# Sorted edge-count stage: one-hot construction shared between the Vector and Scalar engines, and the reuse order of the Scalar engine's distance buffer

A Trainium2 kernel in raw Bass, reviewed for correctness before it was run.

## The reference

~~~python
import numpy as np
import jax
import jax.numpy as jnp
def _softmax(x, axis=-1):
    return jax.nn.softmax(x, axis=axis)
def _gelu(x):
    return jax.nn.gelu(x, approximate=True)
def _silu(x):
    return jax.nn.silu(x)
def _sigmoid(x):
    return jax.nn.sigmoid(x)
def _layernorm(x, axis=-1, eps=1e-05):
    m = jnp.mean(x, axis=axis, keepdims=True)
    v = jnp.var(x, axis=axis, keepdims=True)
    return (x - m) / jnp.sqrt(v + eps)
def _scatter_add(tgt, idx, src, axis=0):
    return tgt.at[idx].add(src)
def _segment_sum(src, seg, n):
    return jax.ops.segment_sum(src, seg, n)
kernel_name = 'mk_gnn_resnorm_d2_gnn_r8_84562c'
def setup_inputs(seed: int=0):
    np.random.seed(seed)
    _w = jnp.asarray
    def _rec_inputs():
        import jax
        import jax.numpy as jnp
        _gk = jax.random.key(seed)
        x = -6.415e-05 + 1 * jax.random.normal(jax.random.fold_in(_gk, 1), (1250, 512), jnp.float32)
        _s = jax.random.randint(jax.random.fold_in(_gk, 2), (20000,), 0, 1250, jnp.int32)
        _d = jax.random.randint(jax.random.fold_in(_gk, 3), (20000,), 0, 1250, jnp.int32)
        _loop = jnp.arange(1250, dtype=jnp.int32)
        src = jnp.concatenate([_s, _d, _loop])
        dst = jnp.concatenate([_d, _s, _loop])
        _o = jnp.argsort(dst, stable=True)
        src = src[_o]
        dst = dst[_o]
        return (x, src, dst)
    x, src, dst = _rec_inputs()
    def _L0_gnn_setup():
        import jax, jax.numpy as jnp
        import numpy as np
        NEG_SLOPE = 0.2
        HEADS = 8
        def gat_conv(x, src, dst, W, att_src, att_dst, bias, heads, out_ch):
            N = x.shape[0]
            h = (x @ W).reshape(N, heads, out_ch)
            a_src = jnp.einsum('nhc,hc->nh', h, att_src)
            a_dst = jnp.einsum('nhc,hc->nh', h, att_dst)
            e = jax.nn.leaky_relu(a_src[src] + a_dst[dst], NEG_SLOPE)
            m = jax.ops.segment_max(e, dst, num_segments=N)
            m = jnp.where(jnp.isfinite(m), m, jnp.zeros_like(m))
            ex = jnp.exp(e - m[dst])
            s = jax.ops.segment_sum(ex, dst, num_segments=N)
            alpha = ex / (s[dst] + 1e-16)
            msg = h[src] * alpha[:, :, None]
            out = jax.ops.segment_sum(msg, dst, num_segments=N)
            return out.reshape(N, heads * out_ch) + bias
        key = jax.random.key(seed)
        ks = jax.random.split(key, 12)
        N, F_in, nhid, heads, ncls, E = (2500, 512, 128, HEADS, 64, 25000)
        x = jax.random.normal(ks[0], (N, F_in), dtype=jnp.float32)
        edge_index = jax.random.randint(ks[1], (2, E), 0, N, dtype=jnp.int32)
        def lin(k, fi, fo):
            return jax.random.normal(k, (fi, fo), dtype=jnp.float32) / np.sqrt(fi)
        W1 = lin(ks[2], F_in, heads * nhid)
        att_src1 = jax.random.normal(ks[3], (heads, nhid), dtype=jnp.float32) / np.sqrt(nhid)
        att_dst1 = jax.random.normal(ks[4], (heads, nhid), dtype=jnp.float32) / np.sqrt(nhid)
        b1 = jnp.zeros((heads * nhid,), dtype=jnp.float32)
        W2 = lin(ks[5], heads * nhid, heads * ncls)
        att_src2 = jax.random.normal(ks[6], (heads, ncls), dtype=jnp.float32) / np.sqrt(ncls)
        att_dst2 = jax.random.normal(ks[7], (heads, ncls), dtype=jnp.float32) / np.sqrt(ncls)
        b2 = jnp.zeros((heads * ncls,), dtype=jnp.float32)
        return {'x': x, 'edge_index': edge_index, 'W1': W1, 'att_src1': att_src1, 'att_dst1': att_dst1, 'b1': b1, 'W2': W2, 'att_src2': att_src2, 'att_dst2': att_dst2, 'b2': b2}
    _L0_gnn_all = _L0_gnn_setup()
    _L0_gnn_in = {k: v for k, v in _L0_gnn_all.items() if k in ('W1', 'att_src1', 'att_dst1', 'b1', 'W2', 'att_src2', 'att_dst2', 'b2')}
    del _L0_gnn_all
    def _L1_gnn_setup():
        import jax, jax.numpy as jnp
        import numpy as np
        D = 512
        H = 8
        DH = D // H
        F = 256
        L = 2
        N = 2500
        E = 40000
        EPS = 1e-05
        def _xavier(key, shape):
            fan_out, fan_in = (shape[-2], shape[-1])
            lim = float(np.sqrt(6.0 / (fan_in + fan_out)))
            return jax.random.uniform(key, shape, jnp.float32, -lim, lim)
        def _batchnorm(x, g, b):
            mu = jnp.mean(x, axis=0)
            var = jnp.mean(jnp.square(x - mu), axis=0)
            return (x - mu) * jax.lax.rsqrt(var + EPS) * g + b
        def _layernorm(x, g, b):
            mu = jnp.mean(x, axis=-1, keepdims=True)
            var = jnp.mean(jnp.square(x - mu), axis=-1, keepdims=True)
            return (x - mu) * jax.lax.rsqrt(var + EPS) * g + b
        key = jax.random.key(seed)
        ks = jax.random.split(key, 12)
        src = jax.random.normal(ks[0], (N, D), jnp.float32)
        edge_index = jax.random.randint(ks[1], (2, E), 0, N)
        return {'src': src, 'edge_index': edge_index, 'Wq': _xavier(ks[2], (L, D, D)), 'bq': jnp.zeros((L, D), jnp.float32), 'Wk': _xavier(ks[3], (L, D, D)), 'Wv': _xavier(ks[4], (L, D, D)), 'Wo': _xavier(ks[5], (L, D, D)), 'bo': jnp.zeros((L, D), jnp.float32), 'W1': _xavier(ks[6], (L, F, D)), 'b1': jnp.zeros((L, F), jnp.float32), 'W2': _xavier(ks[7], (L, D, F)), 'b2': jnp.zeros((L, D), jnp.float32), 'g1': jnp.ones((L, D), jnp.float32), 'beta1': jnp.zeros((L, D), jnp.float32), 'g2': jnp.ones((L, D), jnp.float32), 'beta2': jnp.zeros((L, D), jnp.float32), 'ln_g': jnp.ones((D,), jnp.float32), 'ln_b': jnp.zeros((D,), jnp.float32)}
    _L1_gnn_all = _L1_gnn_setup()
    _L1_gnn_in = {k: v for k, v in _L1_gnn_all.items() if k in ('Wq', 'bq', 'Wk', 'Wv', 'Wo', 'bo', 'W1', 'b1', 'W2', 'b2', 'g1', 'beta1', 'g2', 'beta2', 'ln_g', 'ln_b')}
    del _L1_gnn_all
    return {'x': x, 'src': src, 'dst': dst, 'L0_gnn_W1': _L0_gnn_in['W1'], 'L0_gnn_att_src1': _L0_gnn_in['att_src1'], 'L0_gnn_att_dst1': _L0_gnn_in['att_dst1'], 'L0_gnn_b1': _L0_gnn_in['b1'], 'L0_gnn_W2': _L0_gnn_in['W2'], 'L0_gnn_att_src2': _L0_gnn_in['att_src2'], 'L0_gnn_att_dst2': _L0_gnn_in['att_dst2'], 'L0_gnn_b2': _L0_gnn_in['b2'], 'L1_gnn_Wq': _L1_gnn_in['Wq'], 'L1_gnn_bq': _L1_gnn_in['bq'], 'L1_gnn_Wk': _L1_gnn_in['Wk'], 'L1_gnn_Wv': _L1_gnn_in['Wv'], 'L1_gnn_Wo': _L1_gnn_in['Wo'], 'L1_gnn_bo': _L1_gnn_in['bo'], 'L1_gnn_W1': _L1_gnn_in['W1'], 'L1_gnn_b1': _L1_gnn_in['b1'], 'L1_gnn_W2': _L1_gnn_in['W2'], 'L1_gnn_b2': _L1_gnn_in['b2'], 'L1_gnn_g1': _L1_gnn_in['g1'], 'L1_gnn_beta1': _L1_gnn_in['beta1'], 'L1_gnn_g2': _L1_gnn_in['g2'], 'L1_gnn_beta2': _L1_gnn_in['beta2'], 'L1_gnn_ln_g': _L1_gnn_in['ln_g'], 'L1_gnn_ln_b': _L1_gnn_in['ln_b']}
def reference(x, src, dst, L0_gnn_W1, L0_gnn_att_src1, L0_gnn_att_dst1, L0_gnn_b1, L0_gnn_W2, L0_gnn_att_src2, L0_gnn_att_dst2, L0_gnn_b2, L1_gnn_Wq, L1_gnn_bq, L1_gnn_Wk, L1_gnn_Wv, L1_gnn_Wo, L1_gnn_bo, L1_gnn_W1, L1_gnn_b1, L1_gnn_W2, L1_gnn_b2, L1_gnn_g1, L1_gnn_beta1, L1_gnn_g2, L1_gnn_beta2, L1_gnn_ln_g, L1_gnn_ln_b):
    import jax
    import jax.numpy as jnp
    def _L0_gnn_ref(x, edge_index, W1, att_src1, att_dst1, b1, W2, att_src2, att_dst2, b2):
        import jax, jax.numpy as jnp
        import numpy as np
        NEG_SLOPE = 0.2
        HEADS = 8
        def gat_conv(x, src, dst, W, att_src, att_dst, bias, heads, out_ch):
            N = x.shape[0]
            h = (x @ W).reshape(N, heads, out_ch)
            a_src = jnp.einsum('nhc,hc->nh', h, att_src)
            a_dst = jnp.einsum('nhc,hc->nh', h, att_dst)
            e = jax.nn.leaky_relu(a_src[src] + a_dst[dst], NEG_SLOPE)
            m = jax.ops.segment_max(e, dst, num_segments=N)
            m = jnp.where(jnp.isfinite(m), m, jnp.zeros_like(m))
            ex = jnp.exp(e - m[dst])
            s = jax.ops.segment_sum(ex, dst, num_segments=N)
            alpha = ex / (s[dst] + 1e-16)
            msg = h[src] * alpha[:, :, None]
            out = jax.ops.segment_sum(msg, dst, num_segments=N)
            return out.reshape(N, heads * out_ch) + bias
        N = x.shape[0]
        nhid = att_src1.shape[1]
        ncls = att_src2.shape[1]
        loop = jnp.arange(N, dtype=edge_index.dtype)
        src = jnp.concatenate([edge_index[0], loop])
        dst = jnp.concatenate([edge_index[1], loop])
        h = gat_conv(x, src, dst, W1, att_src1, att_dst1, b1, HEADS, nhid)
        h = jax.nn.relu(h)
        out = gat_conv(h, src, dst, W2, att_src2, att_dst2, b2, HEADS, ncls)
        return jax.nn.log_softmax(out, axis=1)
    def _L1_gnn_ref(src, edge_index, Wq, bq, Wk, Wv, Wo, bo, W1, b1, W2, b2, g1, beta1, g2, beta2, ln_g, ln_b):
        import jax, jax.numpy as jnp
        import numpy as np
        D = 512
        H = 8
        DH = D // H
        F = 256
        L = 2
        N = 2500
        E = 40000
        EPS = 1e-05
        def _xavier(key, shape):
            fan_out, fan_in = (shape[-2], shape[-1])
            lim = float(np.sqrt(6.0 / (fan_in + fan_out)))
            return jax.random.uniform(key, shape, jnp.float32, -lim, lim)
        def _batchnorm(x, g, b):
            mu = jnp.mean(x, axis=0)
            var = jnp.mean(jnp.square(x - mu), axis=0)
            return (x - mu) * jax.lax.rsqrt(var + EPS) * g + b
        def _layernorm(x, g, b):
            mu = jnp.mean(x, axis=-1, keepdims=True)
            var = jnp.mean(jnp.square(x - mu), axis=-1, keepdims=True)
            return (x - mu) * jax.lax.rsqrt(var + EPS) * g + b
        n = src.shape[0]
        scaling = float(DH) ** (-0.5)
        tgt = edge_index[1]
        srcidx = edge_index[0]
        x = src
        for l in range(L):
            q = ((x @ Wq[l].T + bq[l]) * scaling).reshape(n, H, DH)
            k = (x @ Wk[l].T).reshape(n, H, DH)
            v = (x @ Wv[l].T).reshape(n, H, DH)
            scores = jnp.einsum('ehd,ehd->eh', q[tgt], k[srcidx])
            m = jax.ops.segment_max(scores, tgt, num_segments=n)
            p = jnp.exp(scores - m[tgt])
            s = jax.ops.segment_sum(p, tgt, num_segments=n)
            w = p / (s[tgt] + 1e-16)
            agg = jax.ops.segment_sum(w[:, :, None] * v[srcidx], tgt, num_segments=n)
            attn = agg.reshape(n, D) @ Wo[l].T + bo[l]
            x = _batchnorm(x + attn, g1[l], beta1[l])
            ff = jax.nn.relu(x @ W1[l].T + b1[l]) @ W2[l].T + b2[l]
            x = _batchnorm(x + ff, g2[l], beta2[l])
        return _layernorm(x, ln_g, ln_b)
    edge_index = jnp.stack([src, dst])
    x = _layernorm(x + _L0_gnn_ref(x, edge_index, L0_gnn_W1, L0_gnn_att_src1, L0_gnn_att_dst1, L0_gnn_b1, L0_gnn_W2, L0_gnn_att_src2, L0_gnn_att_dst2, L0_gnn_b2), axis=-1)
    x = _layernorm(x + _L1_gnn_ref(x, edge_index, L1_gnn_Wq, L1_gnn_bq, L1_gnn_Wk, L1_gnn_Wv, L1_gnn_Wo, L1_gnn_bo, L1_gnn_W1, L1_gnn_b1, L1_gnn_W2, L1_gnn_b2, L1_gnn_g1, L1_gnn_beta1, L1_gnn_g2, L1_gnn_beta2, L1_gnn_ln_g, L1_gnn_ln_b), axis=-1)
    return x
_drawn_inputs = setup_inputs
def setup_inputs(seed=0):
    import zlib
    import numpy as np
    out = dict(_drawn_inputs(seed))
    spreads = {'L0_gnn_b1': (0.0, 0.1),
     'L0_gnn_b2': (0.0, 0.1),
     'L1_gnn_bq': (0.0, 0.363),
     'L1_gnn_bo': (0.0, 0.8),
     'L1_gnn_b1': (0.0, 0.267),
     'L1_gnn_b2': (0.0, 0.8),
     'L1_gnn_g1': (1.0, 0.2),
     'L1_gnn_beta1': (0.0, 0.1),
     'L1_gnn_g2': (1.0, 0.2),
     'L1_gnn_beta2': (0.0, 0.1),
     'L1_gnn_ln_g': (1.0, 0.2),
     'L1_gnn_ln_b': (0.0, 0.1)}
    factors = {'L0_gnn_att_dst1': 8.0, 'L0_gnn_att_src2': 8.0, 'L0_gnn_att_dst2': 8.0}
    for name, (base, spread) in spreads.items():
        noise = np.random.default_rng([zlib.crc32(name.encode()), seed]).standard_normal(out[name].shape)
        drawn = base * np.exp(spread * noise) if base else spread * noise
        out[name] = jnp.asarray(drawn.astype(out[name].dtype))
    for name, factor in factors.items():
        out[name] = (out[name] * factor).astype(out[name].dtype)
    return out
~~~

## The kernel before

This version failed with a data race:

~~~text
RaceCondition: Single-core race (core 0)
WRITE(distance_cs) without proper synchronization with prior op READ(distance_cs) which is Activation instruction #7, but this WRITE is only synchronized with Activation instructions through #4.
Prior Instruction I-726 : ACT Activation wait:S[distance_done_cs]>=4 out=[dt.bfloat16@offset_hot_cs_set+2250:[[12000, 125], [1, 250]]] in=[dt.bfloat16@distance_cs_set:[[2000, 125], [1, 250]], dt.float32@ones_set:[[1, 125], [1, 1]], -1, 0] func=ActivationFunctionType.Relu  update:S[act_made_cs]++1
Current Instruction I-730 : ACT Activation out=[dt.bfloat16@distance_cs_set:[[2000, 125], [1, 250]]] in=[dt.float16@node_row_set:[[1250, 125], [1, 250]], dt.float32@minus_offsets_set+24:[[356, 125], [1, 1]], 1, 0] func=ActivationFunctionType.Abs  update:S[distance_done_cs]++1
~~~

Parts that the change does not touch are left out, as marked.

~~~python
import itertools
import math
from contextlib import ExitStack, contextmanager
import concourse.bass as bass
from concourse import mybir
ALU = mybir.AluOpType
ACT = mybir.ActivationFunctionType
AX_X = mybir.AxisListType.X
F32 = mybir.dt.float32
F32R = mybir.dt.float32r
F16 = mybir.dt.float16
BF16 = mybir.dt.bfloat16
I32 = mybir.dt.int32
BANK = 512
NEG_SLOPE = 0.2
GAIN = 1 / NEG_SLOPE
EPS = 1e-5
TINY = 1e-16
NO_EDGE = -1e30
FLOOR = -1e29
LEAST_COUNT = 2.0 ** -64
EXP_LN = "natural_log_exp_and_others"
# ... lines 23 to 56 left out
    if last.live():
        eng.wait_ge(sems[step.slot], (last.turn + 1) * (16 * dmas))
class Unit:
    def __init__(self, head, tile, heads, tiles):
        self.head, self.tile, self.heads, self.tiles = head, tile, heads, tiles
    def shift(self, d):
        v = self.tile + d
        return Unit(self.head + v // self.tiles, v % self.tiles, self.heads, self.tiles)
    def live(self):
        return not isinstance(self.head, int) or 0 <= self.head < self.heads
    def number(self):
        return self.head * self.tiles + self.tile
    def starts(self, head):
        return isinstance(self.head, int) and self.head == head and self.tile == 0
def run_units(eng, heads, tiles, emit):
    for t in range(tiles):
        emit(Unit(0, t, heads, tiles))
    with eng.Fori(1, heads - 1) as h:
        for t in range(tiles):
            emit(Unit(h, t, heads, tiles))
    for h in (heads - 1, heads):
        for t in range(tiles):
            emit(Unit(h, t, heads, tiles))
def wait_unit(eng, sem, unit, ago=0):
    count = unit.number() - ago + 1
    if not isinstance(count, int) or count > 0:
        eng.wait_ge(sem, count)
class Kernel:
    def __init__(self, nc, x, src):
        self.nc = nc
        self.N, self.D = x.shape
        self.P = divisor(self.N)
        self.T = self.N // self.P
        self.H = 8
        self.E = src.shape[0]
        self.chunks = self.E // self.P
        self.chunk_rows = divisor(self.chunks)
        self.ctx = ExitStack()
    def sb(self, name, shape, dt=F32):
        return self.ctx.enter_context(self.nc.sbuf_tensor(name, shape, dt))
    def sem(self, name):
        self.stage_sems.append(self.nc.alloc_semaphore(name))
        return self.stage_sems[-1]
    @contextmanager
    def stage(self, name):
        self.stage_sems = []
        with ExitStack() as buffers:
            yield buffers
        self.nc.clear_and_free_semaphores(self.stage_sems)
        self.nc.all_engine_barrier()
    def first_chunk(self, group):
        middle = self.stride * (2 * group + 1) / (2 * self.cycle)
        return self.pad_left + math.floor(middle - self.reach / 2 + 0.5)
    def dram(self, name, shape, dt=F32):
        return self.nc.dram_tensor(name, shape, dt, kind="Internal").ap()
def stage_edges(k, src, dst):
    nc, P, N = k.nc, k.P, k.N
    rows, parts = k.chunk_rows, k.chunks // k.chunk_rows
    cols = slice(k.pad_left, k.pad_left + k.chunks)
    with k.stage("stage_edges") as ctx:
        ends_int = ctx.enter_context(nc.sbuf_tensor("ends_int", [rows, 2, parts, P], I32))
        ends_f32 = ctx.enter_context(nc.sbuf_tensor("ends_f32", [rows, 2, parts, P], F32))
        part = ctx.enter_context(nc.sbuf_tensor("part", [P, k.chunks], F32))
        key = ctx.enter_context(nc.sbuf_tensor("key", [P, k.chunk_cols], F32))
        group_base = ctx.enter_context(nc.sbuf_tensor("group_base", [P, k.groups], F32))
        ends_loaded = k.sem("ends_loaded")
        ends_cast = k.sem("ends_cast")
        ends_turned = k.sem("ends_turned")
        zeroed = k.sem("zeroed")
        padded = k.sem("padded")
        ident_made = k.sem("ident_made")
        based = k.sem("based")
        cols_saved = k.sem("cols_saved")
        part_step = k.sem("part_step")
        key_done = k.sem("key_done")
        block = ctx.enter_context(nc.Block("edges"))
        @block.sync
        def _(sp):
            for i, ends in enumerate((src, dst)):
                sp.dma_start(ends_int[:, i], ends.rearrange("(a p e) -> p a e", a=parts, p=rows)).then_inc(ends_loaded, 16)
        @block.gpsimd
        def _(pool):
            pool.memset(k.ident[:], 0.0).then_inc(zeroed, 1)
            pool.wait_ge(zeroed, 1)
            pool.affine_select(out=k.ident[:], in_=k.ident[:], compare_op=ALU.not_equal, fill=1.0,
                               base=0, pattern=[[-1, 128]], channel_multiplier=1).then_inc(ident_made, 1)
            pool.iota(group_base[:], [[k.P, k.groups]], base=0, channel_multiplier=0,
                      allow_small_or_imprecise_dtypes=True).then_inc(based, 1)
            pool.iota(k.node_row[:], [[1, N]], base=0, channel_multiplier=0,
                      allow_small_or_imprecise_dtypes=True)
            pool.iota(k.slot_rows[:], [[1, P], [0, k.reach]], base=0, channel_multiplier=0,
                      allow_small_or_imprecise_dtypes=True)
            pool.memset(k.ones[:], 1.0)
        @block.vector
        def _(dve):
            dve.memset(k.end_cols[:], -1.0).then_inc(padded, 1)
            dve.memset(k.offsets[:], -1.0).then_inc(padded, 1)
            dve.memset(key[:], -1.0).then_inc(padded, 1)
            dve.wait_ge(ends_loaded, 32)
            dve.tensor_copy(ends_f32[:], ends_int[:]).then_inc(ends_cast, 1)
            dve.wait_ge(padded, 3)
            for i in range(2):
                dve.wait_ge(ends_turned, i + 1)
                dve.tensor_copy(k.end_cols[:, i, cols], k.psum[0:P, i * BANK:i * BANK + k.chunks]).then_inc(cols_saved, 1)
            dve.wait_ge(cols_saved, 2)
            dve.tensor_scalar(k.minus_targets[:], k.end_cols[:, 1], -1.0, None, ALU.mult)
            dve.tensor_scalar(part[:], k.end_cols[:, 0, cols], float(k.span), None, ALU.is_ge).then_inc(part_step, 1)
            for i in range(2, k.parts):
                dve.wait_ge(part_step, i - 1)
                dve.scalar_tensor_tensor(part[:], k.end_cols[:, 0, cols], float(i * k.span), part[:], ALU.is_ge, ALU.add
                                         ).then_inc(part_step, 1)
            dve.wait_ge(part_step, k.parts - 1)
            dve.scalar_tensor_tensor(key[:, cols], k.end_cols[:, 1, cols], float(k.parts), part[:], ALU.mult, ALU.add
                                     ).then_inc(key_done, 1)
            dve.scalar_tensor_tensor(k.offsets[:, cols], part[:], -float(k.span), k.end_cols[:, 0, cols], ALU.mult, ALU.add)
            dve.tensor_scalar(k.minus_offsets[:, cols], k.end_cols[:, 0, cols], -1.0, None, ALU.mult).then_inc(key_done, 1)
            dve.wait_ge(key_done, 2)
            dve.scalar_tensor_tensor(k.minus_offsets[:, cols], part[:], float(k.span), k.minus_offsets[:, cols], ALU.mult, ALU.add)
            dve.wait_ge(based, 1)
            for m in range(k.cycle):
                at = k.first_chunk(m)
                windows = key[:, at:at + k.stride * (k.groups // k.cycle)].rearrange("p (q c) -> p q c", c=k.stride)[:, :, 0:k.reach]
                base = group_base[:].rearrange("p (q m) -> p q m", m=k.cycle)[:, :, m:m + 1]
                out = k.group_keys[:].rearrange("p (q m) c -> p q m c", m=k.cycle)[:, :, m]
                dve.tensor_tensor(out, windows, base.to_broadcast([P, k.groups // k.cycle, k.reach]), ALU.subtract)
        @block.tensor
        def _(pe):
            pe.wait_ge(ident_made, 1)
            pe.wait_ge(ends_cast, 1)
            for i in range(2):
                for a in range(parts):
                    turned = pe.transpose(k.psum[0:P, i * BANK + a * rows:i * BANK + (a + 1) * rows],
                                          ends_f32[:, i, a], k.ident[0:rows, 0:rows])
                turned.then_inc(ends_turned, 1)
def stage_count_sorted(k, count_blocks):
    nc, P, T, N, E = k.nc, k.P, k.T, k.N, k.E
    G, R, W, RING = k.groups, k.reach, k.span, 48
    per_tile = G // T
    first = [k.first_chunk(g) for g in range(G)]
    fresh = [list(range(first[0], first[0] + R))] + [list(range(first[g - 1] + R, first[g] + R)) for g in range(1, G)]
    by_act = [chunks[len(chunks) - (len(chunks) + 1) // 3:] for chunks in fresh]
    by_dve = [chunks[:len(chunks) - len(act_chunks)] for chunks, act_chunks in zip(fresh, by_act)]
    act_total = list(itertools.accumulate(len(v) for v in by_act))
    dve_total = list(itertools.accumulate(len(v) for v in by_dve))
    most = max(len(v) for v in by_act)
    def last_group(chunk):
        return max(g for g in range(G) if first[g] <= chunk)
    with k.stage("stage_count_sorted") as ctx:
        def sb(what, shape, dt=F32):
            return ctx.enter_context(nc.sbuf_tensor(f"{what}_cs", shape, dt))
        offset_hot = sb("offset_hot", [P, RING, W], BF16)
        distance = sb("distance", [P, 2, most, W], BF16)
        key_hot = sb("key_hot", [P, 2, P, R], BF16)
        counts = sb("counts", [P, 2, per_tile, W])
        group_total, row_total = sb("group_total", [P, G]), sb("row_total", [P, 1])
        dve_made, act_made, distance_done, key_ready, group_done, group_saved, total_step = (
            k.sem(f"{what}_cs") for what in ("dve_made", "act_made", "distance_done", "key_ready", "group_done",
                                             "group_saved", "total_step"))
        stored, loaded = ([k.sem(f"{what}{i}_cs") for i in range(2)] for what in ("stored", "loaded"))
        block = ctx.enter_context(nc.Block("count_sorted"))
        def sums(g):
            at = g % 4 * BANK
            return k.psum[0:P, at:at + W]
        def wait_ring(eng, chunk):
            old = chunk - RING
            if old >= first[0]:
                eng.wait_ge(group_done, last_group(old) + 1)
        @block.sync
        def _(sp):
            def load(t):
                sp.wait_ge(stored[t % 2], 16 * (t // 2 + 1))
                sp.dma_start(k.log_counts[:, t, :], count_blocks[t * per_tile * P:(t + 1) * per_tile * P, :].rearrange(
                    "(d i) j -> d (i j)", i=k.parts)).then_inc(loaded[t % 2], 16)
            for t in range(T):
                sp.wait_ge(group_saved, (t + 1) * per_tile)
                sp.dma_start(count_blocks[t * per_tile * P:(t + 1) * per_tile * P, :].rearrange("(g p) j -> p g j", p=P),
                             counts[:, t % 2]).then_inc(stored[t % 2], 16)
                if t > 0:
                    load(t - 1)
            load(T - 1)
            for i in range(2):
                sp.wait_ge(loaded[i], 16 * (T // 2))
        @block.vector
        def _(dve):
            for g in range(G):
                for c in by_dve[g]:
                    wait_ring(dve, c)
                    dve.tensor_scalar(offset_hot[:, c % RING], k.node_row[0:P, 0:W], k.offsets[:, c:c + 1], None, ALU.is_equal
                                      ).then_inc(dve_made, 1)
                if g >= 2:
                    dve.wait_ge(group_done, g - 1)
                dve.tensor_tensor(key_hot[:, g % 2], k.slot_rows[:], k.group_keys[:, g:g + 1, :].to_broadcast([P, P, R]), ALU.is_equal
                                  ).then_inc(key_ready, 1)
            dve.wait_ge(group_saved, G)
            dve.tensor_reduce(row_total[:], group_total[:], AX_X, ALU.add).then_inc(total_step, 1)
            dve.wait_ge(total_step, 2)
            dve.tensor_copy(k.edges_found[:], k.psum[0:1, 6 * BANK:6 * BANK + 1])
        @block.scalar
        def _(act):
            def distances(g):
                for i, c in enumerate(by_act[g]):
                    act.activation(distance[:, g % 2, i], k.node_row[0:P, 0:W], ACT.Abs, bias=k.minus_offsets[:, c:c + 1]
                                   ).then_inc(distance_done, 1)
            def hots(g):
                act.wait_ge(distance_done, act_total[g])
                for i, c in enumerate(by_act[g]):
                    wait_ring(act, c)
                    act.activation(offset_hot[:, c % RING], distance[:, g % 2, i], ACT.Relu, scale=-1.0, bias=k.ones[0:P, :]
                                   ).then_inc(act_made, 1)
            def save(g):
                t = g // per_tile
                act.wait_ge(group_done, g + 1)
                if g % per_tile == 0 and t >= 2:
                    act.wait_ge(stored[t % 2], 16 * (t // 2))
                act.activation(counts[:, t % 2, g % per_tile], sums(g), ACT.Copy, accum_out=group_total[:, g:g + 1]
                               ).then_inc(group_saved, 1)
            distances(0)
            for g in range(G + 2):
                if g + 1 < G:
                    distances(g + 1)
                if g < G:
                    hots(g)
                if g >= 2:
                    save(g - 2)
        @block.tensor
        def _(pe):
            for g in range(G):
                pe.wait_ge(dve_made, dve_total[g])
                pe.wait_ge(act_made, act_total[g])
                pe.wait_ge(key_ready, g + 1)
                if g >= 4:
                    pe.wait_ge(group_saved, g - 3)
                for r in range(R):
                    product = pe.matmul(sums(g), key_hot[:, g % 2, :, r], offset_hot[:, (first[g] + r) % RING],
                                        start=r == 0, stop=r == R - 1)
                product.then_inc(group_done, 1)
            pe.wait_ge(total_step, 1)
            pe.matmul(k.psum[0:1, 6 * BANK:6 * BANK + 1], row_total[:], k.ones[0:P, 0:1], start=True, stop=True
                      ).then_inc(total_step, 1)
def stage_count_all(k):
    nc, P, T, N = k.nc, k.P, k.T, k.N
    name = "count_all"
    R = divisor(k.chunks, 8)
    groups = k.chunks // R
    batches = [(R * b // 3, R * (b + 1) // 3) for b in range(3)]
    with k.stage("stage_count_all") as ctx:
        src_hot = ctx.enter_context(nc.sbuf_tensor(f"src_hot_{name}", [P, R, N], BF16))
        distance = ctx.enter_context(nc.sbuf_tensor(f"distance_{name}", [P, R, P], F32))
        dst_hot = ctx.enter_context(nc.sbuf_tensor(f"dst_hot_{name}", [P, R, P], BF16))
        src_ready = k.sem(f"src_ready_{name}")
        distance_done = k.sem(f"distance_done_{name}")
        dst_ready = k.sem(f"dst_ready_{name}")
        hot_free = k.sem(f"hot_free_{name}")
        sums_free = k.sem(f"sums_free_{name}")
        block = ctx.enter_context(nc.Block(name))
        def sums(slot, a, n):
            return k.psum[0:P, 3 * BANK * slot + a:3 * BANK * slot + a + n]
        @block.vector
        def _(dve):
            dve.sem_inc(hot_free, R)
            with dve.Fori(0, T) as t:
                with dve.Fori(0, groups) as g:
                    for r in range(R):
                        c = k.pad_left + g * R + r
                        dve.wait_ge(hot_free, (t * groups + g) * R + r + 1)
                        dve.tensor_scalar(src_hot[:, r], k.node_row[0:P, :], k.end_cols[:, 0, bass.ds(c, 1)], None,
                                          ALU.is_equal).then_inc(src_ready, 1)
        @block.tensor
        def _(pe):
            def group(t, slot, g, first, last):
                for r in range(R):
                    pe.wait_ge(src_ready, (t * groups + g) * R + r + 1)
                    pe.wait_ge(dst_ready, (t * groups + g) * R + r + 1)
                    for a, n in pieces(N):
                        product = pe.matmul(sums(slot, a, n), dst_hot[:, r], src_hot[:, r, a:a + n],
                                            start=first and r == 0, stop=last and r == R - 1)
                    product.then_inc(hot_free, 1)
            def tile(t, slot):
                pe.wait_ge(sums_free, t + 1)
                group(t, slot, 0, True, False)
                with pe.Fori(1, groups - 1) as g:
                    group(t, slot, g, False, False)
                group(t, slot, groups - 1, False, True)
            with pe.Fori(0, T // 2) as i:
                tile(i * 2, 0)
                tile(i * 2 + 1, 1)
        @block.scalar
        def _(act):
            act.sem_inc(sums_free, 2)
            def group(t, g):
                done = (t * groups + g) * R
                for b in range(len(batches) + 1):
                    if b < len(batches):
                        lo, hi = batches[b]
                        for r in range(lo, hi):
                            act.activation(distance[:, r], k.node_row[0:P, bass.ds(t * P, P)], ACT.Abs,
                                           bias=k.minus_targets[:, bass.ds(k.pad_left + g * R + r, 1)]).then_inc(distance_done, 1)
                    if b > 0:
                        lo, hi = batches[b - 1]
                        act.wait_ge(distance_done, done + hi)
                        act.wait_ge(hot_free, done + hi)
                        later = b + 1 - len(batches)
                        used = done + batches[later][1] - (R if later < 0 else 0)
                        if not isinstance(used, int) or used > 0:
                            act.wait_ge(dst_ready, used)
                        act.activation(dst_hot[:, lo:hi], distance[:, lo:hi], ACT.Relu, scale=-1.0, bias=k.ones[0:P, :]
                                       ).then_inc(dst_ready, hi - lo)
            def save(t, slot):
                act.wait_ge(hot_free, (t + 1) * groups * R + R)
                act.copy(k.log_counts[:, t, :], sums(slot, 0, N)).then_inc(sums_free, 1)
            def tile(t, slot, first):
                group(t, 0)
                if not first:
                    save(t - 1, 1 - slot)
                with act.Fori(1, groups) as g:
                    group(t, g)
            tile(0, 0, True)
            tile(1, 1, False)
            with act.Fori(1, T // 2) as i:
                tile(i * 2, 0, False)
                tile(i * 2 + 1, 1, False)
            save(T - 1, 1)
def stage_logs(k):
    nc, P, T, N = k.nc, k.P, k.T, k.N
    with k.stage("stage_logs") as ctx:
        logs = ctx.enter_context(nc.sbuf_tensor("logs", [P, 2, N], F32))
        fence = ctx.enter_context(nc.sbuf_tensor("fence", [P, 2, N], F32))
        loop_counts = ctx.enter_context(nc.sbuf_tensor("loop_counts", [P, 2, P], F32))
        loop_logs = ctx.enter_context(nc.sbuf_tensor("loop_logs", [P, 2, P], F32))
        loop_fence = ctx.enter_context(nc.sbuf_tensor("loop_fence", [P, 2, P], F32))
        least = ctx.enter_context(nc.sbuf_tensor("least", [P, 1], F32))
        least_set = k.sem("least_set")
        loops_added = k.sem("loops_added")
        fences_ready = k.sem("fences_ready")
        logs_ready = k.sem("logs_ready")
        tile_done = k.sem("tile_done")
        rows_done = k.sem("rows_done")
        block = ctx.enter_context(nc.Block("logs"))
        def diag(t):
            return k.log_counts[:, t, bass.ds(t * P, P)]
        @block.gpsimd
        def _(pool):
            pool.memset(least[:], LEAST_COUNT).then_inc(least_set, 1)
            pool.sem_inc(tile_done, 2)
            with pool.Fori(0, T // 2) as i:
                for slot in range(2):
                    t = i * 2 + slot
                    pool.wait_ge(tile_done, t + 1)
                    pool.tensor_tensor(loop_counts[:, slot], diag(t), k.ident[0:P, 0:P], ALU.add).then_inc(loops_added, 1)
        @block.scalar
        def _(act):
            act.preload_act_table_set(EXP_LN)
            act.wait_ge(least_set, 1)
            def step(s):
                wait_item(act, rows_done, s, ago=2)
                act.activation(logs[:, s.slot], k.log_counts[:, s.item, :], ACT.Ln, bias=least[:])
                act.wait_ge(tile_done, s.item + 1)
                wait_item(act, loops_added, s)
                act.activation(loop_logs[:, s.slot], loop_counts[:, s.slot], ACT.Ln, bias=least[:]).then_inc(logs_ready, 1)
            run_steps(act, T, 0, step)
        @block.vector
        def _(dve):
            def step(s):
                last = s.back(2)
                if last.live():
                    wait_item(dve, rows_done, last)
                    dve.scalar_tensor_tensor(diag(last.item), loop_logs[:, last.slot], GAIN, loop_fence[:, last.slot],
                                             ALU.mult, ALU.min).then_inc(tile_done, 1)
                if s.live():
                    dve.tensor_scalar(fence[:, s.slot], k.log_counts[:, s.item, :], -0.5, -2 * NO_EDGE, ALU.add, ALU.mult)
                m = s.back(1)
                if m.live():
                    wait_item(dve, fences_ready, m)
                    wait_item(dve, logs_ready, m)
                    block_at = bass.ds(m.item * P, P)
                    dve.tensor_tensor(k.plain_diag[:, m.item, :], logs[:, m.slot, block_at], fence[:, m.slot, block_at], ALU.min)
                    dve.scalar_tensor_tensor(k.log_counts[:, m.item, :], logs[:, m.slot], GAIN, fence[:, m.slot],
                                             ALU.mult, ALU.min).then_inc(rows_done, 1)
                if s.live():
                    wait_item(dve, loops_added, s)
                    dve.tensor_scalar(loop_fence[:, s.slot], loop_counts[:, s.slot], -0.5, -2 * NO_EDGE, ALU.add, ALU.mult
                                      ).then_inc(fences_ready, 1)
            run_steps(dve, T, 2, step)
def stage_gat_project(k, name, rows, row_bias, w, att_src, att_dst, h_sb, a_dst, a_src_rows):
    nc, P, T, N, H = k.nc, k.P, k.T, k.N, k.H
    relu = row_bias is not None
    K = w.shape[0] // 128
    M = w.shape[1]
    CH = M // H
    KB = -(-K // 4)
    MB = M // BANK
    with k.stage("stage_gat_project") as ctx:
        def sb(what, shape, dt=F32):
            return ctx.enter_context(nc.sbuf_tensor(f"{what}_{name}", shape, dt))
        w_f32 = sb("w_f32", [128, K, M])
        w_high = sb("w_high", [128, K, M], F32R)
        w_low = sb("w_low", [128, K, M], F32R)
        att = sb("att", [P, 2, M])
        x_rows = sb("x_rows", [P, 2, K * 128])
        x_high = sb("x_high", [128, 2, K, P], F32R)
        x_low = sb("x_low", [128, 2, K, P], F32R)
# ... lines 458 to 603 left out
def stage_gat_attend(k, name, h_sb, a_dst, a_src_rows, out_rows):
    nc, P, T, N, H = k.nc, k.P, k.T, k.N, k.H
    CH = h_sb.shape[2] // H
    B = T // 2
    HALF = BANK // 2
    with k.stage("stage_gat_attend") as ctx:
        def sb(what, shape, dt=F32):
            return ctx.enter_context(nc.sbuf_tensor(f"{what}_{name}", shape, dt))
# ... lines 612 to 752 left out
def stage_gat_finish(k, gat_rows, bias, x, x_rows, x_cols):
    nc, P, T, N, D = k.nc, k.P, k.T, k.N, k.D
    C = D // 128
    with k.stage("stage_gat_finish") as ctx:
        def sb(what, shape, dt=F32):
            return ctx.enter_context(nc.sbuf_tensor(f"{what}_gf", shape, dt))
# ... lines 759 to 775 left out
        PARTS = 5
# ... lines 777 to 865 left out
def weight_rows(k, ctx, name, weights):
    parts = [(w, o) for w in weights for o in range(w.shape[0] // 128)]
    rows = ctx.enter_context(k.nc.sbuf_tensor(f"w_rows_{name}", [128, len(parts), max(w.shape[1] for w in weights)], F32))
# ... lines 869 to 911 left out
def halves(nc, ctx, name, ins, outs):
    return [ctx.enter_context(nc.sbuf_tensor(f"{name}_{half}", [128, ins, outs], F32R)) for half in ("high", "low")]
# ... lines 914 to 917 left out
def stage_qkv(k, x_cols, wq, wk, wv, bq, q_halves, k_halves, v_rows):
    nc, P, T, N, D, H = k.nc, k.P, k.T, k.N, k.D, k.H
    C, CH = D // 128, D // H
    W, CHUNKS = 2 * P, T // 2
    SCALE = float(CH) ** -0.5
    with k.stage("stage_qkv") as ctx:
        def sb(what, shape, dt=F32):
            return ctx.enter_context(nc.sbuf_tensor(f"{what}_qkv", shape, dt))
# ... lines 926 to 1045 left out
def stage_attend(k, q_halves, k_halves, v_rows, out_cols, loads):
    nc, P, T, N, D, H = k.nc, k.P, k.T, k.N, k.D, k.H
    CH = D // H
    B = T // 2
    U = 2 * T
    HALF = BANK // 2
    with k.stage("stage_attend") as ctx:
        def sb(what, shape, dt=F32):
            return ctx.enter_context(nc.sbuf_tensor(f"{what}_att", shape, dt))
# ... lines 1055 to 1224 left out
def stage_out(k, a_cols, x_cols, w, bo, y, stats):
    nc, P, T, N, D = k.nc, k.P, k.T, k.N, k.D
    C = D // 128
    W, CHUNKS = 2 * P, T // 2
    with k.stage("stage_out") as ctx:
        def sb(what, shape, dt=F32):
            return ctx.enter_context(nc.sbuf_tensor(f"{what}_out", shape, dt))
# ... lines 1232 to 1293 left out
def stage_feed_forward(k, w1, b1, w2, b2, y, stats):
    nc, P, T, N, D = k.nc, k.P, k.T, k.N, k.D
    C, F = D // 128, b1.shape[0] // 128
    W, CHUNKS = 2 * P, T // 2
    with k.stage("stage_feed_forward") as ctx:
        def sb(what, shape, dt=F32):
            return ctx.enter_context(nc.sbuf_tensor(f"{what}_ff", shape, dt))
# ... lines 1301 to 1383 left out
def stage_batch_norm(k, name, gamma, beta, stats, y, x_cols):
    nc, N, D = k.nc, k.N, k.D
    C = D // 128
    with k.stage("stage_batch_norm") as ctx:
        def sb(what, shape, dt=F32):
            return ctx.enter_context(nc.sbuf_tensor(f"{what}_{name}", shape, dt))
# ... lines 1390 to 1433 left out
def stage_final(k, x_cols, ln_g, ln_b, x_rows, out):
    nc, P, T, N, D = k.nc, k.P, k.T, k.N, k.D
    C = D // 128
    with k.stage("stage_final") as ctx:
        def sb(what, shape, dt=F32):
            return ctx.enter_context(nc.sbuf_tensor(f"{what}_fin", shape, dt))
# ... lines 1440 to 1450 left out
        PARTS = 5
# ... lines 1452 to 1527 left out
def build(nc, **a):
    src, dst, x = a["src"], a["dst"], a["x"]
    k = Kernel(nc, x, src)
    P, T, N, D, H = k.P, k.T, k.N, k.D, k.H
    with k.ctx:
        k.psum = k.ctx.enter_context(nc.psum_tensor("banks", [128, 8 * BANK], F32))
# ... lines 1534 to 1538 left out
        k.plain_diag = diag_ctx.enter_context(nc.sbuf_tensor("plain_diag", [P, T, P], F32))
        with ExitStack() as edge_ctx:
# ... lines 1541 to 1548 left out
            k.node_row = edge_ctx.enter_context(nc.sbuf_tensor("node_row", [128, N], F16))
            k.slot_rows = edge_ctx.enter_context(nc.sbuf_tensor("slot_rows", [P, P, k.reach], F16))
            k.group_keys = edge_ctx.enter_context(nc.sbuf_tensor("group_keys", [P, k.groups, k.reach], F16))
            k.minus_targets, k.offsets, k.minus_offsets = (
                edge_ctx.enter_context(nc.sbuf_tensor(what, [P, k.chunk_cols], F32))
                for what in ("minus_targets", "offsets", "minus_offsets"))
            k.end_cols = edge_ctx.enter_context(nc.sbuf_tensor("end_cols", [P, 2, k.chunk_cols], F32))
# ... lines 1556 to 1568 left out
        for name, rows, width, w, att_src, att_dst, row_bias, out_rows in (
                ("gat1", x, hidden, a["L0_gnn_W1"], a["L0_gnn_att_src1"], a["L0_gnn_att_dst1"], None, gat1_rows),
                ("gat2", gat1_rows, classes, a["L0_gnn_W2"], a["L0_gnn_att_src2"], a["L0_gnn_att_dst2"], a["L0_gnn_b1"], gat2_rows)):
            with ExitStack() as gat_ctx:
                h_sb = gat_ctx.enter_context(nc.sbuf_tensor(f"h_{name}", [P, T, width], F32))
                a_dst = gat_ctx.enter_context(nc.sbuf_tensor(f"a_dst_{name}", [P, T, H], F32))
# ... lines 1575 to 1582 left out
        C, F, CH = D // 128, w["W1"].shape[1] // 128, D // H
        q_halves = k.dram("q_halves", [D, 2, N])
        att_cols = k.dram("att_cols", [D, N])
        with nc.Fori(0, w["Wq"].shape[0]) as layer, ExitStack() as ctx:
            Wq, Wk, Wv, Wo, W1, W2 = (w[name][layer] for name in ("Wq", "Wk", "Wv", "Wo", "W1", "W2"))
            k_halves = ctx.enter_context(nc.sbuf_tensor("k_halves", [2 * CH, H, N], F32R))
            v_rows = ctx.enter_context(nc.sbuf_tensor("v_rows", [P, T, D], F32))
# ... lines 1590 to 1597 left out
            y = ctx.enter_context(nc.sbuf_tensor("y", [128, C, N], F32))
            stats = ctx.enter_context(nc.sbuf_tensor("chunk_stats", [128, C, T // 2, 6], F32))
# ... lines 1600 to 1606 left out
INPUTS = ("x", "src", "dst") + tuple(f"L0_gnn_{name}" for name in (
    "W1", "att_src1", "att_dst1", "b1", "W2", "att_src2", "att_dst2", "b2")) + tuple(f"L1_gnn_{name}" for name in (
        "Wq", "bq", "Wk", "Wv", "Wo", "bo", "W1", "b1", "W2", "b2", "g1", "beta1", "g2", "beta2", "ln_g", "ln_b"))
def kernel(**inputs):
# ... lines 1611 to 1615 left out
    for name in INPUTS:
        array = np.ascontiguousarray(inputs[name])
        arrays[f"in_{name}_dram"] = array
        args[name] = nc.dram_tensor(f"in_{name}_dram", array.shape, mybir.dt.from_np(array.dtype), kind="ExternalInput").ap()
    args["out"] = nc.dram_tensor("out_0_dram", inputs["x"].shape, F32, kind="ExternalOutput").ap()
# ... lines 1621 to 1624 left out
~~~

## The change

The stage counts edges per (target, source) block. It sorts chunks of edges into 50 key groups and multiplies a one-hot of the keys by a one-hot of the source offsets on TensorE. One third of the offset one-hots are made on ScalarE as `Relu(1 - |node - offset|)`, through a double-buffered `distance` tile that is filled one group ahead. The change makes `distances(g)` wait until the Relu reads of group `g - 2` have completed before it rewrites that half of the buffer.

~~~diff
--- before.py
+++ after.py
@@ -253,8 +253,10 @@
             dve.tensor_copy(k.edges_found[:], k.psum[0:1, 6 * BANK:6 * BANK + 1])
         @block.scalar
         def _(act):
             def distances(g):
+                if g >= 2:
+                    act.wait_ge(act_made, act_total[g - 2])
                 for i, c in enumerate(by_act[g]):
                     act.activation(distance[:, g % 2, i], k.node_row[0:P, 0:W], ACT.Abs, bias=k.minus_offsets[:, c:c + 1]
                                    ).then_inc(distance_done, 1)
             def hots(g):
~~~

## The check

The check is the build for the chip, then a run in the instruction-level simulator with its race detector on. The run must end, and the outputs must be finite and agree with the reference within bounds. The ways it can end:

A. it passes
B. a data race: two accesses to the same memory (SBUF, PSUM or DRAM) that nothing orders, a PSUM bank conflict among them
C. a semaphore race: a wait that different increments can meet, or an increment or clear that is not ordered with a wait and can change what the wait sees
D. deadlock or hang: instructions wait on each other for ever, whether the build finds the cycle, the simulator stops, or the run times out
E. NaN or inf turns up in an output or on the way
F. wrong values: finite, but they differ from the reference by more than the check allows
G. a read of memory that was never written or still holds another tile's data, or an access out of bounds
H. the build refuses the kernel: no space, an operand or instruction that the hardware rules do not allow, or a check of the builder such as low-precision accumulation
I. the chip stops the program with an error

## The review, before the run

**Sizes.** P=125, N=1250, T=10, W=250, so there are 5 parts, G=50 groups and 41250/125=330 chunks. The old trace fixes the rest. A `distance` row of 2000 gives `most`=4, and a `minus_offsets` row of 356 gives `chunk_cols`. The first ACT chunks are 9 (group 0) and 24 (group 2). All of this fits stride 33, cycle 5, `reach`=13 and `pad_left`=3: `first_chunk(4)` = 26, and 26+330 = 356.

**The changed wait.** `distances(g)` now runs `act.wait_ge(act_made, act_total[g - 2])`. `act_total` is inclusive, so this covers every Relu of group g-2, the last readers of `distance[:, g % 2]`. For g=2 the wait is for 4, the four Relus of `hots(0)`. `distances(2)` is issued after `hots(0)` in ACT program order, so the wait cannot block itself. The reported race is closed. The write-after-write is closed too, because those Relus waited on `distance_done`.

**Ring `offset_hot`.** `wait_ring` waits for `last_group(old) + 1` on `group_done`. The PE had waited on both `dve_made` and `act_made`, so a slot passing between DVE and ACT is ordered. For group g the demand is at most group g-6. ACT's `save` already lags only two groups, so there is no cycle.

**`key_hot`, PSUM, `counts`.**
- `key_hot[g % 2]` is rewritten after `group_done >= g - 1`. Safe.
- Bank `g % 4` is rewritten after `group_saved >= g - 3`. Safe, with no bank conflict.
- `counts[t % 2]` is rewritten after `stored[t % 2]` reaches 16·(t//2). The store of t+2 follows that wait through `group_saved`, so increments of two stores do not mix.
- `loaded` is only waited for at its full 80. Safe.
- `total_step` goes DVE then PE, in a chain. Safe.

**Uninitialised columns.** `stage_edges` pads with `dve.memset(k.end_cols[:], -1.0)`, `dve.memset(k.offsets[:], -1.0)` and a memset of `key`. `minus_targets` is computed from the whole padded `end_cols`. `minus_offsets` is different. Both of its writes go to `k.minus_offsets[:, cols]` with `cols` = 3..332, and no visible line fills columns 0..2 or 333..355.

DVE uses `k.offsets`, which is padded, so chunks 0..2 are harmless there. ACT takes the last third of each group's fresh chunks:
- group 0: fresh 0..12, ACT 9..12, all real columns;
- `first[48]` = 3+floor(314.1) = 317 and `first[49]` = 3+floor(320.7) = 323;
- group 49: fresh 330..335, six chunks, and (6+1)//3 = 2 go to ACT: 334 and 335.

Both lie past column 332. So `distances(49)` runs `ACT.Abs` with `bias=k.minus_offsets[:, 334:335]`, bytes nothing has written. This appears to be the first stage, so no earlier data is likely to lie there, and the simulator holds NaN. Padded keys of -1 match no slot, but 0·NaN in the matmul is still NaN. Every count of group 49 would be spoiled, and `group_total` with it. The old run stopped at group 2 and never reached this.

A memset in the omitted part of `build` would close this, but engine work in this file sits in stage blocks.

**Numerics otherwise.** Offsets and node indices are integers below 250, exact in fp16 and bf16. A rounded larger distance still gives Relu 0. Group keys rounded in fp16 stay outside 0..124.

**Build.** The old version built, and the change adds only waits.

Least trusted: the pad columns of `minus_offsets` read by ACT in the last group. The read of unwritten memory is the cause, and it may be reported as a NaN.

A 12%, B 6%, C 2%, D 2%, E 31%, F 4%, G 41%, H 1%, I 1%

Forecast: G.

## The result

The version read memory that it had not written, or went out of bounds.

~~~text
RuntimeError: Attempt to read data for sbuf tensor minus_offsets (id: 16) accessed memory that's uninitialized
~~~

## The repair

A later version passed the same check. Against the failing version:

~~~diff
--- before.py
+++ after.py
@@ -145,22 +145,23 @@
             pool.iota(k.node_row[:], [[1, N]], base=0, channel_multiplier=0,
                       allow_small_or_imprecise_dtypes=True)
             pool.iota(k.slot_rows[:], [[1, P], [0, k.reach]], base=0, channel_multiplier=0,
                       allow_small_or_imprecise_dtypes=True)
             pool.memset(k.ones[:], 1.0)
         @block.vector
         def _(dve):
             dve.memset(k.end_cols[:], -1.0).then_inc(padded, 1)
             dve.memset(k.offsets[:], -1.0).then_inc(padded, 1)
+            dve.memset(k.minus_offsets[:], 1.0).then_inc(padded, 1)
             dve.memset(key[:], -1.0).then_inc(padded, 1)
             dve.wait_ge(ends_loaded, 32)
             dve.tensor_copy(ends_f32[:], ends_int[:]).then_inc(ends_cast, 1)
-            dve.wait_ge(padded, 3)
+            dve.wait_ge(padded, 4)
             for i in range(2):
                 dve.wait_ge(ends_turned, i + 1)
                 dve.tensor_copy(k.end_cols[:, i, cols], k.psum[0:P, i * BANK:i * BANK + k.chunks]).then_inc(cols_saved, 1)
             dve.wait_ge(cols_saved, 2)
             dve.tensor_scalar(k.minus_targets[:], k.end_cols[:, 1], -1.0, None, ALU.mult)
             dve.tensor_scalar(part[:], k.end_cols[:, 0, cols], float(k.span), None, ALU.is_ge).then_inc(part_step, 1)
             for i in range(2, k.parts):
                 dve.wait_ge(part_step, i - 1)
                 dve.scalar_tensor_tensor(part[:], k.end_cols[:, 0, cols], float(i * k.span), part[:], ALU.is_ge, ALU.add
~~~

## Which parts matter

Each of these was run through the same check:

- only the part of the repair at lines 154 to 154 (from `dve.memset(key[:], -1.0).then_inc(padded, 1)`) of the failing version: passed the check
- only the part of the repair at lines 157 to 157 (from `dve.wait_ge(padded, 3)`) of the failing version: deadlocked ("DeadlockException: Deadlock detected! / simulate(): machine quiescent with 5 timeline(s) still parked — deadlock: /   core 0 I-112: parked on SemWait { wait: SyncWait { sync_type: semaphore, id: 97, ant_name: Some("barrier_Pool_Activation_PE_DVE_SP_release"), wait_mode: sem_ge_imm, wait_value: Some(1), wait_reg: None }, receive_overhead_ns: 4 }")

## Why

**The fault.** `minus_offsets` is written only in part. Both of its writes in `stage_edges` go to `k.minus_offsets[:, cols]`, where `cols` is `slice(k.pad_left, k.pad_left + k.chunks)`. Its two relatives are complete: `dve.memset(k.offsets[:], -1.0)` fills every column of `offsets`, and `minus_targets` is computed from the whole of `k.end_cols[:, 1]`, which a memset had filled.

The reader is `distances(g)` in `stage_count_sorted`, with `bias=k.minus_offsets[:, c:c + 1]`. It takes `c` from `by_act[g]`, and those chunks are not limited to `cols`.

**The arithmetic.** With 41250 edges and P=125 there are 330 chunks. The earlier trace gives a `minus_offsets` row of 356 and a first ACT chunk of 9 in group 0 and 24 in group 2. Stride 33, cycle 5, `reach` 13 and `pad_left` 3 reproduce all of these.
- Written columns are 3 to 332.
- `first_chunk(48)` is 317 and `first_chunk(49)` is 323, so the fresh chunks of group 49 are 330 to 335.
- ACT takes the last (6+1)//3 = 2 of them, 334 and 335.
- Group 0 gives ACT 9 to 12 and group 48 gives it 328 and 329, all written. On these numbers only `distances(49)` reads unwritten columns.

The message names the tensor `minus_offsets`, which fits. It does not print a column or an instruction.

**The change under review.** `act.wait_ge(act_made, act_total[g - 2])` has nothing to do with this fault. It orders the group `g - 2` Relu reads of `distance` before the rewrite. The run no longer stopped at the old race, and the repair keeps the wait. The missing padding was already there; the old version stopped at the first `distances(2)` write, long before group 49.

**The repair.** `dve.memset(k.minus_offsets[:], 1.0).then_inc(padded, 1)` is the cure. Alone it passed the check. The value is right as well: 1.0 is the negative of the pad -1.0 in `offsets`. For any node n ≥ 0 the distance |n + 1| is at least 1, so `Relu(1 - distance)` is 0. ACT then makes the same empty one-hot that DVE's `is_equal` against -1 makes.

`dve.wait_ge(padded, 4)` is not needed to pass. With the memset and the old wait for 3, the first three increments come from `end_cols`, `offsets` and `minus_offsets`, so the later write of `minus_offsets[:, cols]` is still behind its memset. The `key` memset is no longer covered by that wait by count. By the code it still precedes the `key[:, cols]` write: DVE issues it before the cast that releases the PE transposes, and DVE waits for these, `cols_saved` and `part_step` before that write. The run passed. Waiting for 4 keeps the count equal to the number of memsets.

The wait alone deadlocked. In code order, DVE's three memsets raise `padded` to 3, then DVE stands at the wait for 4, and no visible later line or other engine raises it. The line of the tool text quoted shows a timeline parked on a barrier release; that the `padded` wait is the root follows from the code.

**Not settled.** The definitions of `stride`, `reach` and `pad_left` are in left-out lines, and the exact columns rest on values fitted to the trace.

## On a chip

No tool shown objects on the chip's behalf. By the code the harm would depend on the leftover bytes: columns 334 and 335 have key -1, so `key_hot` is 0 there, and a finite leftover bias adds 0 to every count; a leftover NaN pattern could spoil group 49's counts through 0·NaN. What SBUF would hold there on a chip is shown nowhere, and none of this was run.

## The review in hindsight

The review named the cause and the letter. The deciding step was to follow the index range of the reader against that of the writer. It saw that "Both of its writes go to `k.minus_offsets[:, cols]`", then worked out that group 49 gives ACT chunks 334 and 335, past column 332. It also compared `minus_offsets` with `offsets`, which has a memset, and with `minus_targets`, which is computed from a filled tensor. Comparing siblings is what made the gap visible.

It looked beyond the changed line and noted that the old run had stopped at group 2, so that run proved nothing about the later groups.

One small weakness is in the weighting. It wrote "0·NaN in the matmul is still NaN", which is right as arithmetic, and gave E 31% on the view that the unwritten bytes might travel on as a value. The tool refused the read itself, so the spoiled counts it describes were never reached.

## What to carry to other kernels

When a tensor has pad columns, compare the columns each writer fills with the columns each reader can index, at the first and the last trip. If one of several sibling tensors gets a full memset and another does not, work out whether any reader reaches the pads. After a fix for an early failure, check the trips the old run never reached. When a repair raises a wait count past what the existing increments reach, the matching increment must come with it; here the raised wait alone deadlocked.
